# A change to a kernel

A Trainium2 kernel in raw Bass. Each change is traced through the code before it is run; then its result is given, and at the end why.

## The inputs

From the reference program:

~~~python
kernel_name = 'mk_gnn_ffn_d1_gnn_r32_2bf8f6'
~~~

The reference program's inputs, by name, type and shape:

~~~text
x: float32 [50000, 768]
src: int32 [25000]
dst: int32 [25000]
L0_gnn_W: float32 [64, 64]
L0_gnn_attn_l: float32 [1, 12, 64]
L0_gnn_attn_r: float32 [1, 12, 64]
L0_gnn_W_res: float32 [64, 64]
L0_ffn_moe0_W1: float32 [768, 96]
L0_ffn_moe0_b1: float32 [96]
L0_ffn_moe0_W2: float32 [96, 768]
L0_ffn_moe0_b2: float32 [768]
L0_ffn_A1_W: float32 [5, 768, 96]
L0_ffn_A1_b: float32 [5, 96]
L0_ffn_A2_W: float32 [5, 96, 768]
L0_ffn_A2_b: float32 [5, 768]
L0_ffn_G_W: float32 [6, 768, 2]
L0_ffn_mids: int32 [64]
~~~

## The kernel

This version passes the check below. Parts that the changes do not touch are left out, as marked.

~~~python
import numpy as np
import concourse.bass as bass
from concourse import mybir
from contextlib import ExitStack
N_NODES = 50000
N_EDGES = 25000
D = 768
HEADS = 12
DH = D // HEADS
HID = 96
NCLS = 6
NEXP = 5
P = 128
NC = D // P
HC = P // DH
PAIR = 2
U = 28
XR = 14
GR = 7
NT = -(-N_NODES // (P * U)) * U
NQ = NT // PAIR
NP = NT * P
G = 7
BODY = 2 * G
EC = -(-N_EDGES // (P * BODY)) * BODY
NG = EC // G
NB = EC // BODY
EP = EC * P
HG = G * HEADS
EH = EC // 2
FTW = P + HC
PAD_NODE = NP - 1
NO_ROW = 1 << 20
BIG = 1e30
EPS = 1e-5
N_MEMSETS = 10
SLOPE = 0.2
L_NORM = 8
L_FT = 9
L_E = 10
L_SUM = 20
L_AGG = 21
L_BASE = 3
L_RES = 4
L_Y = 5
L_SQ = 6
L_N2 = 9
L_T2 = 10
L_UP = 11
L_DOWN = 14
L_OUT = 15
L_XT = 3
L_ST = 20
GT0 = [[0, 1, 0, 0, 1, 0], [0, 1, 0, 0, 0, 1], [0, 0, 1, 0, 1, 0],
       [0, 0, 1, 0, 0, 1], [0, 0, 0, 1, 1, 0], [0, 0, 0, 1, 0, 1]]
PAIRS = [[(j - 1, k - 1) for j in range(1, 6) for k in range(1, 6) if j != k and g[j] and g[k]] for g in GT0]
def turns(eng, n, drain):
    yield 0
    yield 1
    with eng.Fori(2, n) as b:
        yield b
    for b in range(drain):
        yield n + b
def settle(eng):
    eng.nop(nofuse=True)
def exists(t, n):
    return not isinstance(t, int) or 0 <= t < n
def at_least(eng, sem, value):
    if not isinstance(value, int) or value > 0:
        eng.wait_ge(sem, value)
def gnn_ffn_kernel(nc, x, x_cols, edges, dst_next, dst_prev, dst_ends, chunk_base, sel_heads,
# ... lines 72 to 74 left out
    i32 = mybir.dt.int32
    ALU = mybir.AluOpType
    ACT = mybir.ActivationFunctionType
    AX = mybir.AxisListType
    ds = bass.ds
    with ExitStack() as ctx:
        def sb(name, shape, dt=f32):
            return ctx.enter_context(nc.sbuf_tensor(name, shape, dt))
        def sem(name):
            return ctx.enter_context(nc.semaphore(name))
        agg_d = nc.dram_tensor("agg_scratch", [EP, D], f32).ap()
        tab_d = nc.dram_tensor("tab_scratch", [HG, NG, 4], f32).ap()
        row_d = nc.dram_tensor("row_scratch", [NP, 1], i32).ap()
        cls_d = nc.dram_tensor("cls_scratch", [NCLS, D], f32).ap()
        arena = sb("arena", [P, 42920])
        def part(lo, *shape, rows=P):
            size = 1
            for s in shape:
                size *= s
            flat = arena[0:rows, lo:lo + size]
            if len(shape) == 2:
                return flat.rearrange("p (a b) -> p a b", b=shape[1])
            if len(shape) == 3:
                return flat.rearrange("p (a b c) -> p a b c", b=shape[1], c=shape[2])
            return flat
# ... lines 100 to 117 left out
        row_i = part(16128, 2, EC).bitcast(i32)
        row_f = part(16520, 2, EC)
        eq_f = part(16912, EC)
        sel_sb = part(17108, D, rows=HEADS)
        tb = part(17876, EC, 4, rows=HEADS)
        link = part(18660, EC, rows=HEADS)
        g_f = part(18856, EC, rows=HEADS)
        coef_b = part(19052, 2, 4, EC)
        fix_t = part(20620, 2, EC)
        chain_d = part(21012, 2, EC)
        chain_o = part(21504, 2, EC + 1)
        chain_m = part(21900, 2, EC)
        o_last = part(22292, 2, D, rows=EH)
        o_first = part(23828, 2, D, rows=EH)
        fix_rows = part(25364, 2, D, rows=EH)
        pens = part(34216, 2, EC, rows=HEADS)
        m_run = part(34608, EC + 1, rows=HEADS)
        t_run = part(34806, EC + 1, rows=HEADS)
        gap = part(35004, 4, EC, rows=HEADS)
        coef = part(35788, 4, EC, rows=HEADS)
# ... lines 138 to 144 left out
        ident = sb("ident", [P, P])
# ... lines 146 to 150 left out
        ones = sb("ones", [P, P])
# ... lines 152 to 161 left out
        e_all = sb("e_all", [P, EC + G, 4], i32)
        e_slot = sb("e_slot", [P, 2, G, 4], i32)
        dstbf = sb("dstbf", [P, EC])
# ... lines 165 to 182 left out
        tab = sb("tab", [HG, NG, 4])
        cb_sb = sb("cb_sb", [EH, 2])
        idx_f = sb("idx_f", [EH, 2])
        idx_i = sb("idx_i", [EH, 2], i32)
# ... lines 187 to 201 left out
        ps = ctx.enter_context(nc.psum_tensor("ps", [P, 8, 512], f32))
        def pair(n):
            return ps[:, 2 * n:2 * n + 2, :].rearrange("p a b -> p (a b)")[:, 0:D]
# ... lines 205 to 215 left out
        d_rowinit = sem("d_rowinit")
        s_eqf = sem("s_eqf")
        s_cnt = sem("s_cnt")
        s_idx = sem("s_idx")
# ... lines 220 to 222 left out
        d_scat = [sem(f"d_scat{u}") for u in range(2)]
        s_bn = sem("s_bn")
        s_ag = sem("s_ag")
# ... lines 226 to 234 left out
        s_txd = sem("s_txd")
# ... lines 236 to 239 left out
        s_ecol = sem("s_ecol")
# ... lines 241 to 251 left out
        s_tab = sem("s_tab")
# ... lines 253 to 258 left out
        s_eo = sem("s_eo")
        d_agg = [sem(f"d_agg{u}") for u in range(G)]
        d_tab = sem("d_tab")
        l_tab = sem("l_tab")
        d_last = sem("d_last")
        d_first = sem("d_first")
        s_gap = sem("s_gap")
        s_gexp = sem("s_gexp")
        s_coef = sem("s_coef")
        s_ftr = sem("s_ftr")
        s_cfe = sem("s_cfe")
        s_fixt = sem("s_fixt")
        s_ftb = sem("s_ftb")
        s_frow = sem("s_frow")
        d_fix = sem("d_fix")
        l_fix = sem("l_fix")
# ... lines 275 to 317 left out
        NCONST = 10
        VW = 2 * HEADS + 2
        OFF = 2 * HEADS
        block = ctx.enter_context(nc.Block())
        @block.sync
        def _(sp):
            sp.dma_start(ident[:], eye).then_inc(l_const, 16)
            sp.dma_start(w_dup[:, 0:DH], w_gnn).then_inc(l_const, 16)
            sp.dma_start(w_dup[:, DH:P], w_gnn).then_inc(l_const, 16)
            sp.dma_start(attn_sb[:], attn).then_inc(l_const, 16)
            sp.dma_start(wgv[:, :, 0:P], w_gnn_bd[:, None, :].to_broadcast([P, NC, P])).then_inc(l_const, 16)
            sp.dma_start(wr_bd[:], w_res_bd).then_inc(l_const, 16)
            sp.dma_start(w1_sb[:], w1.rearrange("(c p) h -> p c h", p=P)).then_inc(l_const, 16)
# ... lines 331 to 334 left out
            sp.dma_start(a1b_sb[:], a1b).then_inc(l_cls, 16)
            sp.dma_start(cb_sb[:], chunk_base).then_inc(l_fix, 16)
            sp.wait_ge(s_rowinit, 1)
            sp.dma_start(row_d.rearrange("(p n) o -> p (n o)", p=P), row_init).then_inc(d_rowinit, 16)
            for b in turns(sp, NB, 2):
                for i in range(BODY):
                    co_ = BODY * b + i - L_AGG
                    if exists(co_, EC):
                        v = (i - L_AGG) % G
                        sp.wait_ge(s_eo, co_ + 1)
                        sp.dma_start(agg_v[ds(co_, 1)].rearrange("a p d -> p (a d)"), agg_ring[:, v, :])\
                            .then_inc(d_agg[v], 16)
            sp.wait_ge(s_ecol, EC)
            sp.wait_ge(s_txd, EC)
            sp.wait_ge(s_ag, 2 * EC)
            sp.dma_start(row_i, dst_ends.rearrange("(o n) e -> o n e", o=1).to_broadcast([P, 2, EC])).then_inc(l_fix, 16)
            sp.dma_start(sel_sb, sel_heads).then_inc(l_fix, 16)
            sp.wait_ge(s_tab, NG)
            sp.dma_start(tab_d, tab[:]).then_inc(d_tab, 16)
            sp.wait_ge(d_tab, 16)
            for k in range(G):
                sp.dma_start(tb.rearrange("h (g k) n -> h g k n", k=G)[:, :, k, :],
                             tab_d[k * HEADS:(k + 1) * HEADS]).then_inc(l_tab, 16)
            for u in range(G):
                sp.wait_ge(d_agg[u], 16 * (EC // G))
            sp.dma_start(o_last, tail_v[:, :, P - 1, :]).then_inc(d_last, 16)
            for u in range(2):
                sp.wait_ge(d_scat[u], 16 * (EC // 2))
# ... lines 363 to 412 left out
        def _(pool):
            pool.wait_ge(d_rowinit, 16)
            for b in turns(pool, NB, 1):
                for i in range(BODY):
                    c = BODY * b + i
                    k = i % G
                    if exists(c, EC):
# ... lines 420 to 425 left out
                        pool.indirect_dma_start(xs_ring[:, i, :], None, x,
                                                bass.IndirectOffsetOnAxis(e_slot[:, e, k, 0:1], 0)).then_inc(d_ge[i], 16)
                        pool.indirect_dma_start(xd_ring[:, i, :], None, x,
                                                bass.IndirectOffsetOnAxis(e_slot[:, e, k, 1:2], 0)).then_inc(d_ge[i], 16)
                        pool.indirect_dma_start(row_d, bass.IndirectOffsetOnAxis(e_slot[:, e, k, 2:3], 0),
                                                e_slot[:, e, k, 3:4], None, bounds_check=NP - 1, oob_is_err=False)\
                            .then_inc(d_scat[e], 16)
# ... lines 433 to 438 left out
            for u in range(G):
                pool.wait_ge(d_agg[u], 16 * (EC // G))
            pool.wait_ge(s_idx, 1)
            for n in range(2):
                pool.indirect_dma_start(o_first[:, n, :], None, agg_d,
                                        bass.IndirectOffsetOnAxis(idx_i[:, n:n + 1], 0)).then_inc(d_first, 16)
            pool.wait_ge(s_frow, NC)
            pool.wait_ge(d_last, 16)
            pool.wait_ge(d_first, 32)
            for n in range(2):
                pool.indirect_dma_start(agg_d, bass.IndirectOffsetOnAxis(idx_i[:, n:n + 1], 0),
                                        fix_rows[:, n, :], None).then_inc(d_fix, 16)
            pool.wait_ge(d_fix, 32)
            for b in turns(pool, NT // U, 1):
                for u in range(U):
# ... lines 454 to 467 left out
                    if exists(ty, NT):
# ... lines 469 to 474 left out
                        pool.tensor_scalar(n2[:, v % 2, :], y_ring[:, v, :], nm_n[:, w, k:k + 1],
                                           r_n[:, w, PAIR + k:PAIR + k + 1], ALU.add, ALU.mult).then_inc(s_n2, 1)
                    if exists(tb_, NT):
                        v = (u - L_BASE) % XR
                        g = (u - L_BASE) % GR
                        pool.wait_ge(d_x[v // PAIR], 32 * (2 * b + (u - L_BASE) // XR + 1))
                        pool.wait_ge(s_base, tb_ + 1)
                        settle(pool)
                        pool.indirect_dma_start(g_ring[:, g, :], None, agg_d,
                                                bass.IndirectOffsetOnAxis(nrow[:, v:v + 1], 0),
                                                bounds_check=EP - 1, oob_is_err=False).then_inc(d_g[g], 16)
                    q = b * (U // PAIR) + u // PAIR
                    if u % PAIR == 0 and exists(q - 1, NQ + 3):
# ... lines 488 to 492 left out
        def _(act):
            act.dma_start(e_all[:], edges).then_inc(l_edges, 16)
            act.dma_start(dstp, dst_prev).then_inc(l_edges, 16)
            act.dma_start(dstn, dst_next).then_inc(l_edges, 16)
# ... lines 497 to 527 left out
            act.wait_ge(s_gap, 1)
            nc.scalar.activation(gap, gap, ACT.Exp).then_inc(s_gexp, 1)
            for j in range(NC):
                w = j % 2
                act.wait_ge(s_ftr, j + 1)
                at_least(act, s_fixt, j - 1)
                nc.scalar.activation(coef_b[:, w, :, :].rearrange("p (a b) e -> p a b e", a=2),
                                     ps[:, 2 * w:2 * w + 2, 0:2 * EC].rearrange("p a (b e) -> p a b e", e=EC),
                                     ACT.Copy).then_inc(s_cfe, 1)
                act.wait_ge(s_ftb, j + 1)
                nc.scalar.activation(fix_rows[:, :, j * P:(j + 1) * P],
                                     ps[0:EH, 6 + w, 0:2 * P].rearrange("p (n f) -> p n f", n=2), ACT.Copy)\
                    .then_inc(s_frow, 1)
            for b in turns(act, NT // U, 1):
                for u in range(U):
                    t = b * U + u
                    th = b * (U // PAIR) + (u - L_UP - 2) // PAIR
                    if (u - L_UP) % PAIR == 0 and exists(th, NQ):
# ... lines 546 to 550 left out
                        at_least(act, s_down, PAIR * th - PAIR)
                        nc.scalar.activation(h_hi[0:HID, v, :], ps[0:HID, 6 + v, 0:PAIR * P], ACT.Copy).then_inc(s_hhi, 1)
                    ts = t - 1
                    if u % PAIR == 0 and exists(ts, NT):
# ... lines 555 to 596 left out
        def _(pe):
            pe.wait_ge(l_const, 16 * NCONST)
            pe.wait_ge(s_memset, N_MEMSETS)
            nc.tensor.matmul(ps[:, 0, 0:2 * HEADS], w_dup, attn_sb[:], start=True, stop=True).then_inc(s_attn, 1)
            pe.wait_ge(s_v, 4)
            for c in range(NC):
                last = nc.tensor.matmul(ps[:, 1, 0:2 * HEADS], ones[:], v_sb[:, OFF * c:OFF * c + OFF],
                                        start=(c == 0), stop=(c == NC - 1))
            last.then_inc(s_sv, 1)
            nc.tensor.matmul(ps[:, 2, 0:P], ones[:], wr_bd[:], start=True, stop=True).then_inc(s_csr, 1)
            pe.wait_ge(s_v, 5)
            pe.wait_ge(s_wgv, 3)
            def transposes(dst, src, done):
                for c in range(NC):
                    last = nc.tensor.transpose(dst[:, c * P:(c + 1) * P], src[:, c * P:(c + 1) * P], ident[:])
                last.then_inc(done, 1)
# ... lines 613 to 665 left out
            pe.wait_ge(s_eqf, 1)
            for n in range(2):
                last = nc.tensor.matmul(ps[0:EH, 6, n:n + 1], eq_f[:, n * EH:(n + 1) * EH], ones[:, 0:1],
                                        start=True, stop=True)
            last.then_inc(s_cnt, 1)
            pe.wait_ge(s_coef, 1)
            pe.wait_ge(l_fix, 48)
            pe.wait_ge(d_last, 16)
            pe.wait_ge(d_first, 32)
            pe.wait_ge(s_eo, EC)
            pe.wait_ge(s_idx, 1)
            for j in range(NC):
                w = j % 2
                f = slice(j * P, (j + 1) * P)
                at_least(pe, s_fixt, j - 1)
                for a in range(4):
                    nc.tensor.matmul(ps[:, 2 * w + a // 2, a % 2 * EC:(a % 2 + 1) * EC], sel_sb[:, f], coef[:, a, :],
                                     start=True, stop=True)
                for n in range(2):
                    nc.tensor.transpose(ps[:, 4 + w, n * EH:(n + 1) * EH], o_last[:, n, f], ident[0:EH, 0:EH])
                for n in range(2):
                    last = nc.tensor.transpose(ps[:, 4 + w, EC + n * EH:EC + (n + 1) * EH], o_first[:, n, f],
                                               ident[0:EH, 0:EH])
                last.then_inc(s_ftr, 1)
                jb = j - 1
                if jb >= 0:
                    pe.wait_ge(s_fixt, jb + 1)
                    at_least(pe, s_frow, jb - 1)
                    for n in range(2):
                        last = nc.tensor.transpose(ps[0:EH, 6 + jb % 2, n * P:(n + 1) * P],
                                                   fix_t[:, jb % 2, n * EH:(n + 1) * EH], ident[:])
                    last.then_inc(s_ftb, 1)
            pe.wait_ge(s_fixt, NC)
            pe.wait_ge(s_frow, NC - 2)
            for n in range(2):
                last = nc.tensor.transpose(ps[0:EH, 6 + (NC - 1) % 2, n * P:(n + 1) * P],
                                           fix_t[:, (NC - 1) % 2, n * EH:(n + 1) * EH], ident[:])
            last.then_inc(s_ftb, 1)
            pe.wait_ge(s_frow, NC)
# ... lines 705 to 765 left out
        def _(dve):
            done = [0]
            def link_up(ins):
                done[0] += 1
                ins.then_inc(s_dve, 1)
                dve.wait_ge(s_dve, done[0])
            V = nc.vector
# ... lines 773 to 812 left out
            link_up(V.tensor_copy(w2_hi[:], w2_sb))
            V.tensor_tensor(w2_lo[:], w2_sb, w2_hi[:].bitcast(f32), ALU.subtract).then_inc(s_wgv, 1)
            dve.wait_ge(s_csr, 1)
            V.tensor_copy(csr[:], ps[:, 2, 0:P])
            V.tensor_scalar(csr_neg[:], ps[:, 2, 0:P], -1.0, None, ALU.mult).then_inc(s_wgv, 1)
            def per_head(a):
                return a.rearrange("p (n h) -> p n h", h=HC)
            for b in turns(dve, NB, 2):
                for i in range(BODY):
# ... lines 822 to 824 left out
                    if (i + 6) % G == 0 and exists(ge, NG):
                        q = (i + 6) // G
                        at_least(dve, d_scat[q % 2], 16 * G * (b + q // 2))
                        V.tensor_copy(e_slot[:, q % 2, :, :].rearrange("p a b -> p (a b)"),
                                      e_all[:, ds(G * ge, G), :].rearrange("p a b -> p (a b)")).then_inc(s_es, 1)
                    gv = 2 * b + (i - 7) // G
                    if k == 0 and exists(gv, NG):
                        w = (i - 7) // G % 2
                        dve.wait_ge(s_ag, 2 * G * (gv + 1))
                        V.tensor_scalar(ve_a[:, w, :].rearrange("p (g n) -> p g n", n=2), mvs[:, w, :, 1:4:2],
                                        EPS, None, ALU.add).then_inc(s_ve, 1)
                    gn = 2 * b + (i - 8) // G
                    if k == 1 and exists(gn, NG):
# ... lines 838 to 846 left out
                        V.tensor_copy(same_x[:, w, :].rearrange("p (g h) -> p g h", h=HEADS),
                                      same_f[:, ds(G * gn, G)][:, :, None].to_broadcast([P, G, HEADS])).then_inc(s_dsl, 1)
                    cm = c - L_SUM
                    if exists(cm, EC):
# ... lines 851 to 855 left out
                        V.tensor_tensor(msg, msg,
                                        per_head(alpha[:, w, j * HEADS:(j + 1) * HEADS])[:, :, :, None]
                                        .to_broadcast([P, NC, HC, DH]), ALU.mult).then_inc(s_msg, 1)
                    ca = c - L_AGG
                    if exists(ca, EC):
# ... lines 861 to 865 left out
                        V.scalar_tensor_tensor(agg_ring[:, j, :].rearrange("p (c f) -> p c f", f=P),
                                               csr[:, None, :].to_broadcast([P, NC, P]), nmd_b[:, w, j:j + 1],
                                               pair(2).rearrange("p (c f) -> p c f", f=P), ALU.mult, ALU.add)\
                            .then_inc(s_eo, 1)
                    ce = c - L_E
                    if exists(ce, EC):
# ... lines 872 to 928 left out
                    if exists(c, EC):
# ... lines 930 to 938 left out
                        for side in range(2):
                            settle(dve)
                            V.bn_aggr(mvs[:, w, j, 2 * side:2 * side + 2],
                                      bn_a[:, i % 2, side, :, :].rearrange("p a b -> p (a b)")).then_inc(s_ag, 1)
            dve.wait_ge(l_fix, 48)
            link_up(V.tensor_copy(row_f, row_i))
            V.tensor_tensor(eq_f, dstbf[:], row_f[:, 0, :], ALU.is_equal).then_inc(s_eqf, 1)
            link_up(V.memset(link, 0.0))
            link_up(V.tensor_tensor(link[:, 1:EC], row_f[0:HEADS, 0, 1:EC], row_f[0:HEADS, 1, 0:EC - 1], ALU.is_equal))
            link_up(V.tensor_tensor(g_f, row_f[0:HEADS, 0, :], row_f[0:HEADS, 1, :], ALU.is_equal))
            link_up(V.tensor_tensor(g_f, g_f, link, ALU.mult))
            link_up(V.tensor_scalar(pens[:, 0, :], g_f, 1.0, BIG, ALU.subtract, ALU.mult))
            link_up(V.tensor_scalar(pens[:, 1, :], link, 1.0, BIG, ALU.subtract, ALU.mult))
            link_up(V.memset(m_run, 0.0))
            link_up(V.memset(t_run, 1.0))
            dve.wait_ge(s_cnt, 1)
            link_up(V.tensor_tensor(idx_f[:], ps[0:EH, 6, 0:2], cb_sb[:], ALU.add))
            V.tensor_copy(idx_i[:], idx_f[:]).then_inc(s_idx, 1)
            dve.wait_ge(l_tab, 16 * G)
            m_f, m_l, s_f, s_l = (tb[:, :, n] for n in range(4))
            m_old, m_new = m_run[:, 0:EC], m_run[:, 1:EC + 1]
            t_old, t_new = t_run[:, 0:EC], t_run[:, 1:EC + 1]
            link_up(V.tensor_tensor_scan(m_new, pens[:, 0, :], m_l, -BIG, ALU.add, ALU.max))
            link_up(V.tensor_tensor(gap[:, 0, :], m_old, m_new, ALU.subtract))
            link_up(V.tensor_tensor(gap[:, 1, :], m_l, m_new, ALU.subtract))
            link_up(V.tensor_tensor(gap[:, 2, :], m_old, pens[:, 1, :], ALU.add))
            link_up(V.tensor_tensor(coef[:, 0, :], gap[:, 2, :], m_f, ALU.max))
            link_up(V.tensor_tensor(gap[:, 2, :], m_old, coef[:, 0, :], ALU.subtract))
            link_up(V.tensor_tensor(gap[:, 3, :], m_f, coef[:, 0, :], ALU.subtract))
            V.tensor_scalar(gap, gap, 0.0, -100.0, ALU.min, ALU.max).then_inc(s_gap, 1)
            dve.wait_ge(s_gexp, 1)
            link_up(V.tensor_tensor(gap[:, 0, :], gap[:, 0, :], g_f, ALU.mult))
            link_up(V.tensor_tensor(gap[:, 1, :], gap[:, 1, :], s_l, ALU.mult))
            link_up(V.tensor_tensor(gap[:, 2, :], gap[:, 2, :], link, ALU.mult))
            link_up(V.tensor_tensor(gap[:, 3, :], gap[:, 3, :], s_f, ALU.mult))
            link_up(V.tensor_tensor_scan(t_new, gap[:, 0, :], gap[:, 1, :], 0.0, ALU.mult, ALU.add))
            link_up(V.tensor_tensor(gap[:, 0:4:2, :], gap[:, 0:4:2, :], t_old[:, None, :].to_broadcast([HEADS, 2, EC]),
                                    ALU.mult))
            link_up(V.reciprocal(coef[:, 0, :], t_new))
            link_up(V.tensor_tensor(coef[:, 2, :], gap[:, 2, :], gap[:, 3, :], ALU.add))
            link_up(V.reciprocal(coef[:, 2, :], coef[:, 2, :]))
            link_up(V.tensor_tensor(coef[:, 1, :], gap[:, 1, :], coef[:, 0, :], ALU.mult))
            link_up(V.tensor_tensor(coef[:, 0, :], gap[:, 0, :], coef[:, 0, :], ALU.mult))
            link_up(V.tensor_tensor(coef[:, 3, :], gap[:, 3, :], coef[:, 2, :], ALU.mult))
            link_up(V.tensor_tensor(coef[:, 2, :], gap[:, 2, :], coef[:, 2, :], ALU.mult))
            link_up(V.memset(chain_o, 0.0))
            V.memset(fix_t, 0.0).then_inc(s_coef, 1)
            for j in range(NC):
                w = j % 2
                dve.wait_ge(s_ftr, j + 1)
                dve.wait_ge(s_cfe, j + 1)
                link_up(V.tensor_tensor(chain_d[:, w, :], ps[:, 4 + w, 0:EC], coef_b[:, w, 1, :], ALU.mult))
                link_up(V.tensor_tensor_scan(chain_o[:, w, 1:EC + 1], coef_b[:, w, 0, :], chain_d[:, w, :], 0.0,
                                             ALU.mult, ALU.add))
                link_up(V.tensor_tensor(chain_m[:, w, :], ps[:, 4 + w, EC:2 * EC], coef_b[:, w, 3, :], ALU.mult))
                link_up(V.tensor_tensor(chain_d[:, w, :], chain_o[:, w, 0:EC], coef_b[:, w, 2, :], ALU.mult))
                at_least(dve, s_ftb, j - 1)
                V.tensor_tensor(fix_t[:, w, :], chain_m[:, w, :], chain_d[:, w, :], ALU.add).then_inc(s_fixt, 1)
            for u in range(G):
                dve.wait_ge(d_agg[u], 16 * (EC // G))
            dve.wait_ge(d_fix, 32)
            for b in turns(dve, NT // U, 1):
                for u in range(U):
                    t = b * U + u
                    to = t - L_OUT
                    if exists(to, NT):
                        v = (u - L_OUT) % XR
                        dve.wait_ge(s_down, to + 1)
                        if isinstance(b, int) and to < PAIR:
                            V.tensor_copy(cls_x[:, to, :], y_ring[0:NCLS // PAIR, v, :]).then_inc(s_clsx, 1)
                            dve.wait_ge(s_clsx, to + 1)
                        V.tensor_tensor(y_ring[:, v, :], y_ring[:, v, :], pair(2), ALU.add).then_inc(s_o, 1)
                    ty = t - L_Y
                    if exists(ty, NT):
# ... lines 1013 to 1091 left out
def kernel(x, src, dst, L0_gnn_W, L0_gnn_attn_l, L0_gnn_attn_r, L0_gnn_W_res, L0_ffn_moe0_W1, L0_ffn_moe0_b1,
# ... lines 1093 to 1096 left out
    def rows(a, n, fill):
        a = np.asarray(a)
        return np.concatenate([a, np.full((n - a.shape[0],) + a.shape[1:], fill, a.dtype)])
    def block_diagonal(w):
        out = np.zeros((P, P), w.dtype)
        for i in range(HC):
            out[i * DH:(i + 1) * DH, i * DH:(i + 1) * DH] = w.T
        return out
# ... lines 1105 to 1137 left out
    for name, a in arrays.items():
        a = np.ascontiguousarray(a)
        sent[f"in_{name}"] = a
        args.append(nc.dram_tensor(f"in_{name}", a.shape, mybir.dt.from_np(a.dtype), kind="ExternalInput").ap())
    args.append(nc.dram_tensor("out", (NP, D), mybir.dt.float32, kind="ExternalOutput").ap())
# ... lines 1143 to 1146 left out
~~~

## The check

Each version is built for the chip and then run in the instruction-level simulator with its race detector on. The run must end, and the outputs must be finite and agree with the reference within bounds. A version can fail by a data race, a semaphore race, a deadlock, NaN or inf, wrong values, a read of memory that it has not written, or a refusal by the build. The simulator fills memory that was never written with NaN and refuses most reads of bytes that still belong to an earlier tile. The race detector takes semaphore waits and drains, with what follows from them, as order. Queue order serves between TensorE's matmuls and transposes, except in the row-tile case below; on another engine it does not order a compute instruction's write after an earlier compute instruction's read, whatever the distance. It also counts as data races, when nothing orders them, two engines on one PSUM bank and 32-partition quadrant, reads included; two matmuls from different row tiles of one tiling mode into one bank and quadrant; and two Pool instructions in which different Q7 cores both read or both write the same 16 partitions, the cores being counted from each operand's start partition. A wait on an engine's compute instruction covers its earlier compute instructions. Most reads of SBUF or PSUM bytes last written under another tensor's name are refused, padding included.

## Change 1, to the kernel above

~~~diff
--- before.py
+++ after.py
@@ -86,7 +86,7 @@
         tab_d = nc.dram_tensor("tab_scratch", [HG, NG, 4], f32).ap()
         row_d = nc.dram_tensor("row_scratch", [NP, 1], i32).ap()
         cls_d = nc.dram_tensor("cls_scratch", [NCLS, D], f32).ap()
-        arena = sb("arena", [P, 42920])
+        arena = sb("arena", [P, 44480])
         def part(lo, *shape, rows=P):
             size = 1
             for s in shape:
@@ -115,26 +115,24 @@
         a1_sb = part(0, NC, NEXP, HID)
         a2_sb = part(2880, NEXP, D, rows=HID + 1)
         co = part(6720, 3, D, rows=NCLS)
-        row_i = part(16128, 2, EC).bitcast(i32)
-        row_f = part(16520, 2, EC)
-        eq_f = part(16912, EC)
-        sel_sb = part(17108, D, rows=HEADS)
         tb = part(17876, EC, 4, rows=HEADS)
-        link = part(18660, EC, rows=HEADS)
-        g_f = part(18856, EC, rows=HEADS)
-        coef_b = part(19052, 2, 4, EC)
-        fix_t = part(20620, 2, EC)
-        chain_d = part(21012, 2, EC)
-        chain_o = part(21504, 2, EC + 1)
-        chain_m = part(21900, 2, EC)
+        gap = part(19052, 4, EC, rows=HEADS)
+        coef = part(19836, 4, EC, rows=HEADS)
+        m_run = part(20620, EC + 1, rows=HEADS)
+        t_run = part(20817, EC + 1, rows=HEADS)
+        coef_t = part(21020, 2, 3, HEADS, rows=EH)
         o_last = part(22292, 2, D, rows=EH)
         o_first = part(23828, 2, D, rows=EH)
         fix_rows = part(25364, 2, D, rows=EH)
-        pens = part(34216, 2, EC, rows=HEADS)
-        m_run = part(34608, EC + 1, rows=HEADS)
-        t_run = part(34806, EC + 1, rows=HEADS)
-        gap = part(35004, 4, EC, rows=HEADS)
-        coef = part(35788, 4, EC, rows=HEADS)
+        chain_o = part(27000, NC, EC + 1)
+        keep_b = part(28200, NC, EC)
+        sel_sb = part(42920, D, rows=HEADS)
+        link = part(43688, EC, rows=HEADS)
+        g_f = part(43884, EC, rows=HEADS)
+        pens = part(44080, 2, EC, rows=HEADS)
+        row_i = part(23600, 2, EC).bitcast(i32)
+        row_f = part(24000, 2, EC)
+        eq_f = part(24400, EC)
         w2_sb = part(21504, D, rows=HID + 1)
         w_dup = part(22272, P, rows=DH)
         dstp = part(22400, EC).bitcast(i32)
@@ -221,6 +219,7 @@
         s_es = sem("s_es")
         d_ge = [sem(f"d_ge{u}") for u in range(BODY)]
         d_scat = [sem(f"d_scat{u}") for u in range(2)]
+        d_scat_first = sem("d_scat_first")
         s_bn = sem("s_bn")
         s_ag = sem("s_ag")
         s_ve = sem("s_ve")
@@ -265,8 +264,13 @@
         s_gap = sem("s_gap")
         s_gexp = sem("s_gexp")
         s_coef = sem("s_coef")
+        s_ctp = sem("s_ctp")
+        s_cte = sem("s_cte")
+        s_olast = sem("s_olast")
+        s_keep = sem("s_keep")
+        s_keb = sem("s_keb")
+        s_ofirst = sem("s_ofirst")
         s_ftr = sem("s_ftr")
-        s_cfe = sem("s_cfe")
         s_fixt = sem("s_fixt")
         s_ftb = sem("s_ftb")
         s_frow = sem("s_frow")
@@ -334,6 +338,8 @@
             sp.dma_start(gw_sb[:], gw.rearrange("(c p) g -> p c g", p=P)).then_inc(l_cls, 16)
             sp.dma_start(a1b_sb[:], a1b).then_inc(l_cls, 16)
             sp.dma_start(cb_sb[:], chunk_base).then_inc(l_fix, 16)
+            sp.dma_start(row_i, dst_ends.rearrange("(o n) e -> o n e", o=1).to_broadcast([P, 2, EC])).then_inc(l_fix, 16)
+            sp.dma_start(sel_sb, sel_heads).then_inc(l_fix, 16)
             sp.wait_ge(s_rowinit, 1)
             sp.dma_start(row_d.rearrange("(p n) o -> p (n o)", p=P), row_init).then_inc(d_rowinit, 16)
             for b in turns(sp, NB, 2):
@@ -344,22 +350,12 @@
                         sp.wait_ge(s_eo, co_ + 1)
                         sp.dma_start(agg_v[ds(co_, 1)].rearrange("a p d -> p (a d)"), agg_ring[:, v, :])\
                             .then_inc(d_agg[v], 16)
-            sp.wait_ge(s_ecol, EC)
-            sp.wait_ge(s_txd, EC)
-            sp.wait_ge(s_ag, 2 * EC)
-            sp.dma_start(row_i, dst_ends.rearrange("(o n) e -> o n e", o=1).to_broadcast([P, 2, EC])).then_inc(l_fix, 16)
-            sp.dma_start(sel_sb, sel_heads).then_inc(l_fix, 16)
-            sp.wait_ge(s_tab, NG)
-            sp.dma_start(tab_d, tab[:]).then_inc(d_tab, 16)
-            sp.wait_ge(d_tab, 16)
-            for k in range(G):
-                sp.dma_start(tb.rearrange("h (g k) n -> h g k n", k=G)[:, :, k, :],
-                             tab_d[k * HEADS:(k + 1) * HEADS]).then_inc(l_tab, 16)
             for u in range(G):
                 sp.wait_ge(d_agg[u], 16 * (EC // G))
             sp.dma_start(o_last, tail_v[:, :, P - 1, :]).then_inc(d_last, 16)
-            for u in range(2):
-                sp.wait_ge(d_scat[u], 16 * (EC // 2))
+            sp.wait_ge(d_scat_first, 16 * G)
+            sp.wait_ge(d_scat[0], 16 * (EC // 2 - G))
+            sp.wait_ge(d_scat[1], 16 * (EC // 2))
             for b in turns(sp, NT // U, 1):
                 for u in range(U):
                     t = b * U + u
@@ -411,7 +407,6 @@
             sp.wait_ge(d_cls, 16)
         @block.gpsimd
         def _(pool):
-            pool.wait_ge(d_rowinit, 16)
             for b in turns(pool, NB, 1):
                 for i in range(BODY):
                     c = BODY * b + i
@@ -427,9 +422,16 @@
                                                 bass.IndirectOffsetOnAxis(e_slot[:, e, k, 0:1], 0)).then_inc(d_ge[i], 16)
                         pool.indirect_dma_start(xd_ring[:, i, :], None, x,
                                                 bass.IndirectOffsetOnAxis(e_slot[:, e, k, 1:2], 0)).then_inc(d_ge[i], 16)
-                        pool.indirect_dma_start(row_d, bass.IndirectOffsetOnAxis(e_slot[:, e, k, 2:3], 0),
-                                                e_slot[:, e, k, 3:4], None, bounds_check=NP - 1, oob_is_err=False)\
-                            .then_inc(d_scat[e], 16)
+                        if isinstance(b, int) and c == G:
+                            pool.wait_ge(d_rowinit, 16)
+                        if isinstance(b, int) and BODY <= c < BODY + G:
+                            pool.indirect_dma_start(row_d, bass.IndirectOffsetOnAxis(e_all[:, i, 2:3], 0),
+                                                    e_all[:, i, 3:4], None, bounds_check=NP - 1, oob_is_err=False)\
+                                .then_inc(d_scat_first, 16)
+                        if not isinstance(b, int) or c >= G:
+                            pool.indirect_dma_start(row_d, bass.IndirectOffsetOnAxis(e_slot[:, e, k, 2:3], 0),
+                                                    e_slot[:, e, k, 3:4], None, bounds_check=NP - 1, oob_is_err=False)\
+                                .then_inc(d_scat[e], 16)
                     gp = 2 * b + (i - 10) // G
                     if k == 10 % G and exists(gp, NG):
                         w = (i - 10) // G % 2
@@ -442,13 +444,16 @@
             for n in range(2):
                 pool.indirect_dma_start(o_first[:, n, :], None, agg_d,
                                         bass.IndirectOffsetOnAxis(idx_i[:, n:n + 1], 0)).then_inc(d_first, 16)
-            pool.wait_ge(s_frow, NC)
-            pool.wait_ge(d_last, 16)
             pool.wait_ge(d_first, 32)
+            pool.wait_ge(s_cte, 1)
+            pool.tensor_tensor(o_first.rearrange("p n (h d) -> p n h d", h=HEADS),
+                               o_first.rearrange("p n (h d) -> p n h d", h=HEADS),
+                               coef_t[:, :, 2, :][:, :, :, None].to_broadcast([EH, 2, HEADS, DH]), ALU.mult)\
+                .then_inc(s_ofirst, 1)
             for n in range(2):
+                pool.wait_ge(s_frow, n + 1)
                 pool.indirect_dma_start(agg_d, bass.IndirectOffsetOnAxis(idx_i[:, n:n + 1], 0),
                                         fix_rows[:, n, :], None).then_inc(d_fix, 16)
-            pool.wait_ge(d_fix, 32)
             for b in turns(pool, NT // U, 1):
                 for u in range(U):
                     t = b * U + u
@@ -479,6 +484,8 @@
                         g = (u - L_BASE) % GR
                         pool.wait_ge(d_x[v // PAIR], 32 * (2 * b + (u - L_BASE) // XR + 1))
                         pool.wait_ge(s_base, tb_ + 1)
+                        if isinstance(b, int) and tb_ == 0:
+                            pool.wait_ge(d_fix, 32)
                         settle(pool)
                         pool.indirect_dma_start(g_ring[:, g, :], None, agg_d,
                                                 bass.IndirectOffsetOnAxis(nrow[:, v:v + 1], 0),
@@ -525,19 +532,19 @@
                         at_least(act, s_sum, cf - BODY + 1)
                         nc.scalar.activation(ft_ring[:, vf, :, :].rearrange("p (a b) w -> p a b w", a=2), ft_ps, ACT.Copy)\
                             .then_inc(s_eft, 1)
+            act.wait_ge(s_tab, NG)
+            act.dma_start(tab_d, tab[:]).then_inc(d_tab, 16)
+            act.wait_ge(s_txd, EC)
+            act.wait_ge(s_ag, 2 * EC)
+            act.wait_ge(d_tab, 16)
+            for k in range(G):
+                act.dma_start(tb.rearrange("h (g k) n -> h g k n", k=G)[:, :, k, :],
+                              tab_d[k * HEADS:(k + 1) * HEADS]).then_inc(l_tab, 16)
             act.wait_ge(s_gap, 1)
             nc.scalar.activation(gap, gap, ACT.Exp).then_inc(s_gexp, 1)
-            for j in range(NC):
-                w = j % 2
-                act.wait_ge(s_ftr, j + 1)
-                at_least(act, s_fixt, j - 1)
-                nc.scalar.activation(coef_b[:, w, :, :].rearrange("p (a b) e -> p a b e", a=2),
-                                     ps[:, 2 * w:2 * w + 2, 0:2 * EC].rearrange("p a (b e) -> p a b e", e=EC),
-                                     ACT.Copy).then_inc(s_cfe, 1)
-                act.wait_ge(s_ftb, j + 1)
-                nc.scalar.activation(fix_rows[:, :, j * P:(j + 1) * P],
-                                     ps[0:EH, 6 + w, 0:2 * P].rearrange("p (n f) -> p n f", n=2), ACT.Copy)\
-                    .then_inc(s_frow, 1)
+            act.wait_ge(s_keep, 1)
+            nc.scalar.activation(keep_b.rearrange("p (a b) e -> p a b e", b=2),
+                                 ps[:, 3:6, 0:2 * EC].rearrange("p a (b e) -> p a b e", e=EC), ACT.Copy).then_inc(s_keb, 1)
             for b in turns(act, NT // U, 1):
                 for u in range(U):
                     t = b * U + u
@@ -606,6 +613,11 @@
             nc.tensor.matmul(ps[:, 2, 0:P], ones[:], wr_bd[:], start=True, stop=True).then_inc(s_csr, 1)
             pe.wait_ge(s_v, 5)
             pe.wait_ge(s_wgv, 3)
+            pe.wait_ge(s_eqf, 1)
+            for n in range(2):
+                last = nc.tensor.matmul(ps[0:EH, 6, n:n + 1], eq_f[:, n * EH:(n + 1) * EH], ones[:, 0:1],
+                                        start=True, stop=True)
+            last.then_inc(s_cnt, 1)
             def transposes(dst, src, done):
                 for c in range(NC):
                     last = nc.tensor.transpose(dst[:, c * P:(c + 1) * P], src[:, c * P:(c + 1) * P], ident[:])
@@ -663,45 +675,30 @@
                             last = nc.tensor.matmul(ps[:, 6, 0:HEADS], xd_t[:, vf % 2, n * P:(n + 1) * P],
                                                     v2c[:, n, :], start=(n == 0), stop=(n == NC - 1))
                         last.then_inc(s_sc, 1)
-            pe.wait_ge(s_eqf, 1)
+            pe.wait_ge(s_coef, 1)
+            for a in range(3):
+                for n in range(2):
+                    last = nc.tensor.transpose(ps[0:EH, 7, (3 * n + a) * HEADS:(3 * n + a + 1) * HEADS],
+                                               coef[:, a + 1, n * EH:(n + 1) * EH], ident[0:HEADS, 0:HEADS])
+            last.then_inc(s_ctp, 1)
+            pe.wait_ge(l_fix, 48)
+            pe.wait_ge(s_eo, EC)
+            for j in range(NC):
+                last = nc.tensor.matmul(ps[:, 3 + j // 2, j % 2 * EC:(j % 2 + 1) * EC], sel_sb[:, j * P:(j + 1) * P],
+                                        coef[:, 0, :], start=True, stop=True)
+            last.then_inc(s_keep, 1)
+            pe.wait_ge(s_olast, 1)
+            for j in range(NC):
+                for n in range(2):
+                    last = nc.tensor.transpose(ps[:, j // 2, j % 2 * EC + n * EH:j % 2 * EC + (n + 1) * EH],
+                                               o_last[:, n, j * P:(j + 1) * P], ident[0:EH, 0:EH])
+                last.then_inc(s_ftr, 1)
             for n in range(2):
-                last = nc.tensor.matmul(ps[0:EH, 6, n:n + 1], eq_f[:, n * EH:(n + 1) * EH], ones[:, 0:1],
-                                        start=True, stop=True)
-            last.then_inc(s_cnt, 1)
-            pe.wait_ge(s_coef, 1)
-            pe.wait_ge(l_fix, 48)
-            pe.wait_ge(d_last, 16)
-            pe.wait_ge(d_first, 32)
-            pe.wait_ge(s_eo, EC)
-            pe.wait_ge(s_idx, 1)
-            for j in range(NC):
-                w = j % 2
-                f = slice(j * P, (j + 1) * P)
-                at_least(pe, s_fixt, j - 1)
-                for a in range(4):
-                    nc.tensor.matmul(ps[:, 2 * w + a // 2, a % 2 * EC:(a % 2 + 1) * EC], sel_sb[:, f], coef[:, a, :],
-                                     start=True, stop=True)
-                for n in range(2):
-                    nc.tensor.transpose(ps[:, 4 + w, n * EH:(n + 1) * EH], o_last[:, n, f], ident[0:EH, 0:EH])
-                for n in range(2):
-                    last = nc.tensor.transpose(ps[:, 4 + w, EC + n * EH:EC + (n + 1) * EH], o_first[:, n, f],
-                                               ident[0:EH, 0:EH])
-                last.then_inc(s_ftr, 1)
-                jb = j - 1
-                if jb >= 0:
-                    pe.wait_ge(s_fixt, jb + 1)
-                    at_least(pe, s_frow, jb - 1)
-                    for n in range(2):
-                        last = nc.tensor.transpose(ps[0:EH, 6 + jb % 2, n * P:(n + 1) * P],
-                                                   fix_t[:, jb % 2, n * EH:(n + 1) * EH], ident[:])
-                    last.then_inc(s_ftb, 1)
-            pe.wait_ge(s_fixt, NC)
-            pe.wait_ge(s_frow, NC - 2)
-            for n in range(2):
-                last = nc.tensor.transpose(ps[0:EH, 6 + (NC - 1) % 2, n * P:(n + 1) * P],
-                                           fix_t[:, (NC - 1) % 2, n * EH:(n + 1) * EH], ident[:])
-            last.then_inc(s_ftb, 1)
-            pe.wait_ge(s_frow, NC)
+                for j in range(NC):
+                    pe.wait_ge(s_fixt, NC if n else j + 1)
+                    last = nc.tensor.transpose(ps[0:EH, 6 + j // 4 if n == 0 else j // 4, j % 4 * P:(j % 4 + 1) * P],
+                                               chain_o[:, j, n * EH:(n + 1) * EH], ident[:])
+                last.then_inc(s_ftb, 1)
             for b in turns(pe, NT // U, 1):
                 for u in range(U):
                     t = b * U + u
@@ -824,7 +821,7 @@
                     ge = 2 * b + (i + 6) // G
                     if (i + 6) % G == 0 and exists(ge, NG):
                         q = (i + 6) // G
-                        at_least(dve, d_scat[q % 2], 16 * G * (b + q // 2))
+                        at_least(dve, d_scat[q % 2], 16 * G * b)
                         V.tensor_copy(e_slot[:, q % 2, :, :].rearrange("p a b -> p (a b)"),
                                       e_all[:, ds(G * ge, G), :].rearrange("p a b -> p (a b)")).then_inc(s_es, 1)
                     gv = 2 * b + (i - 7) // G
@@ -833,6 +830,20 @@
                         dve.wait_ge(s_ag, 2 * G * (gv + 1))
                         V.tensor_scalar(ve_a[:, w, :].rearrange("p (g n) -> p g n", n=2), mvs[:, w, :, 1:4:2],
                                         EPS, None, ALU.add).then_inc(s_ve, 1)
+                    if isinstance(b, int) and c == 8:
+                        dve.wait_ge(l_fix, 48)
+                        link_up(V.tensor_copy(row_f, row_i))
+                        V.tensor_tensor(eq_f, dstbf[:], row_f[:, 0, :], ALU.is_equal).then_inc(s_eqf, 1)
+                        link_up(V.memset(link, 0.0))
+                        link_up(V.tensor_tensor(link[:, 1:EC], row_f[0:HEADS, 0, 1:EC], row_f[0:HEADS, 1, 0:EC - 1],
+                                                ALU.is_equal))
+                        link_up(V.tensor_tensor(g_f, row_f[0:HEADS, 0, :], row_f[0:HEADS, 1, :], ALU.is_equal))
+                        link_up(V.tensor_tensor(g_f, g_f, link, ALU.mult))
+                        link_up(V.tensor_scalar(pens[:, 0, :], g_f, 1.0, BIG, ALU.subtract, ALU.mult))
+                        link_up(V.tensor_scalar(pens[:, 1, :], link, 1.0, BIG, ALU.subtract, ALU.mult))
+                        dve.wait_ge(s_cnt, 1)
+                        link_up(V.tensor_tensor(idx_f[:], ps[0:EH, 6, 0:2], cb_sb[:], ALU.add))
+                        V.tensor_copy(idx_i[:], idx_f[:]).then_inc(s_idx, 1)
                     gn = 2 * b + (i - 8) // G
                     if k == 1 and exists(gn, NG):
                         w = (i - 8) // G % 2
@@ -856,6 +867,39 @@
                         V.tensor_tensor(msg, msg,
                                         per_head(alpha[:, w, j * HEADS:(j + 1) * HEADS])[:, :, :, None]
                                         .to_broadcast([P, NC, HC, DH]), ALU.mult).then_inc(s_msg, 1)
+                    if isinstance(b, int) and c == EC + 16:
+                        m_f, m_l, s_f, s_l = (tb[:, :, n] for n in range(4))
+                        m_old, m_new = m_run[:, 0:EC], m_run[:, 1:EC + 1]
+                        t_old, t_new = t_run[:, 0:EC], t_run[:, 1:EC + 1]
+                        link_up(V.memset(m_run, 0.0))
+                        link_up(V.memset(t_run, 1.0))
+                        dve.wait_ge(l_tab, 16 * G)
+                        link_up(V.tensor_tensor_scan(m_new, pens[:, 0, :], m_l, -BIG, ALU.add, ALU.max))
+                        link_up(V.tensor_tensor(gap[:, 0, :], m_old, m_new, ALU.subtract))
+                        link_up(V.tensor_tensor(gap[:, 1, :], m_l, m_new, ALU.subtract))
+                        link_up(V.tensor_tensor(gap[:, 2, :], m_old, pens[:, 1, :], ALU.add))
+                        link_up(V.tensor_tensor(coef[:, 0, :], gap[:, 2, :], m_f, ALU.max))
+                        link_up(V.tensor_tensor(gap[:, 2, :], m_old, coef[:, 0, :], ALU.subtract))
+                        link_up(V.tensor_tensor(gap[:, 3, :], m_f, coef[:, 0, :], ALU.subtract))
+                        V.tensor_scalar(gap, gap, 0.0, -100.0, ALU.min, ALU.max).then_inc(s_gap, 1)
+                    if isinstance(b, int) and c == EC + 18:
+                        dve.wait_ge(s_gexp, 1)
+                        link_up(V.tensor_tensor(gap[:, 0, :], gap[:, 0, :], g_f, ALU.mult))
+                        link_up(V.tensor_tensor(gap[:, 1, :], gap[:, 1, :], s_l, ALU.mult))
+                        link_up(V.tensor_tensor(gap[:, 2, :], gap[:, 2, :], link, ALU.mult))
+                        link_up(V.tensor_tensor(gap[:, 3, :], gap[:, 3, :], s_f, ALU.mult))
+                        link_up(V.tensor_tensor_scan(t_new, gap[:, 0, :], gap[:, 1, :], 0.0, ALU.mult, ALU.add))
+                        link_up(V.tensor_tensor(gap[:, 0:4:2, :], gap[:, 0:4:2, :],
+                                                t_old[:, None, :].to_broadcast([HEADS, 2, EC]), ALU.mult))
+                        link_up(V.reciprocal(coef[:, 0, :], t_new))
+                        link_up(V.tensor_tensor(coef[:, 1, :], gap[:, 1, :], coef[:, 0, :], ALU.mult))
+                    if isinstance(b, int) and c == EC + 19:
+                        link_up(V.tensor_tensor(coef[:, 2, :], gap[:, 2, :], gap[:, 3, :], ALU.add))
+                        link_up(V.reciprocal(coef[:, 2, :], coef[:, 2, :]))
+                        link_up(V.tensor_tensor(coef[:, 0, :], gap[:, 0, :], coef[:, 0, :], ALU.mult))
+                        link_up(V.tensor_tensor(coef[:, 3, :], gap[:, 3, :], coef[:, 2, :], ALU.mult))
+                        link_up(V.tensor_tensor(coef[:, 2, :], gap[:, 2, :], coef[:, 2, :], ALU.mult))
+                        V.memset(chain_o[:, :, 0:1], 0.0).then_inc(s_coef, 1)
                     ca = c - L_AGG
                     if exists(ca, EC):
                         v = (i - L_AGG) % BODY
@@ -940,63 +984,31 @@
                             settle(dve)
                             V.bn_aggr(mvs[:, w, j, 2 * side:2 * side + 2],
                                       bn_a[:, i % 2, side, :, :].rearrange("p a b -> p (a b)")).then_inc(s_ag, 1)
-            dve.wait_ge(l_fix, 48)
-            link_up(V.tensor_copy(row_f, row_i))
-            V.tensor_tensor(eq_f, dstbf[:], row_f[:, 0, :], ALU.is_equal).then_inc(s_eqf, 1)
-            link_up(V.memset(link, 0.0))
-            link_up(V.tensor_tensor(link[:, 1:EC], row_f[0:HEADS, 0, 1:EC], row_f[0:HEADS, 1, 0:EC - 1], ALU.is_equal))
-            link_up(V.tensor_tensor(g_f, row_f[0:HEADS, 0, :], row_f[0:HEADS, 1, :], ALU.is_equal))
-            link_up(V.tensor_tensor(g_f, g_f, link, ALU.mult))
-            link_up(V.tensor_scalar(pens[:, 0, :], g_f, 1.0, BIG, ALU.subtract, ALU.mult))
-            link_up(V.tensor_scalar(pens[:, 1, :], link, 1.0, BIG, ALU.subtract, ALU.mult))
-            link_up(V.memset(m_run, 0.0))
-            link_up(V.memset(t_run, 1.0))
-            dve.wait_ge(s_cnt, 1)
-            link_up(V.tensor_tensor(idx_f[:], ps[0:EH, 6, 0:2], cb_sb[:], ALU.add))
-            V.tensor_copy(idx_i[:], idx_f[:]).then_inc(s_idx, 1)
-            dve.wait_ge(l_tab, 16 * G)
-            m_f, m_l, s_f, s_l = (tb[:, :, n] for n in range(4))
-            m_old, m_new = m_run[:, 0:EC], m_run[:, 1:EC + 1]
-            t_old, t_new = t_run[:, 0:EC], t_run[:, 1:EC + 1]
-            link_up(V.tensor_tensor_scan(m_new, pens[:, 0, :], m_l, -BIG, ALU.add, ALU.max))
-            link_up(V.tensor_tensor(gap[:, 0, :], m_old, m_new, ALU.subtract))
-            link_up(V.tensor_tensor(gap[:, 1, :], m_l, m_new, ALU.subtract))
-            link_up(V.tensor_tensor(gap[:, 2, :], m_old, pens[:, 1, :], ALU.add))
-            link_up(V.tensor_tensor(coef[:, 0, :], gap[:, 2, :], m_f, ALU.max))
-            link_up(V.tensor_tensor(gap[:, 2, :], m_old, coef[:, 0, :], ALU.subtract))
-            link_up(V.tensor_tensor(gap[:, 3, :], m_f, coef[:, 0, :], ALU.subtract))
-            V.tensor_scalar(gap, gap, 0.0, -100.0, ALU.min, ALU.max).then_inc(s_gap, 1)
-            dve.wait_ge(s_gexp, 1)
-            link_up(V.tensor_tensor(gap[:, 0, :], gap[:, 0, :], g_f, ALU.mult))
-            link_up(V.tensor_tensor(gap[:, 1, :], gap[:, 1, :], s_l, ALU.mult))
-            link_up(V.tensor_tensor(gap[:, 2, :], gap[:, 2, :], link, ALU.mult))
-            link_up(V.tensor_tensor(gap[:, 3, :], gap[:, 3, :], s_f, ALU.mult))
-            link_up(V.tensor_tensor_scan(t_new, gap[:, 0, :], gap[:, 1, :], 0.0, ALU.mult, ALU.add))
-            link_up(V.tensor_tensor(gap[:, 0:4:2, :], gap[:, 0:4:2, :], t_old[:, None, :].to_broadcast([HEADS, 2, EC]),
-                                    ALU.mult))
-            link_up(V.reciprocal(coef[:, 0, :], t_new))
-            link_up(V.tensor_tensor(coef[:, 2, :], gap[:, 2, :], gap[:, 3, :], ALU.add))
-            link_up(V.reciprocal(coef[:, 2, :], coef[:, 2, :]))
-            link_up(V.tensor_tensor(coef[:, 1, :], gap[:, 1, :], coef[:, 0, :], ALU.mult))
-            link_up(V.tensor_tensor(coef[:, 0, :], gap[:, 0, :], coef[:, 0, :], ALU.mult))
-            link_up(V.tensor_tensor(coef[:, 3, :], gap[:, 3, :], coef[:, 2, :], ALU.mult))
-            link_up(V.tensor_tensor(coef[:, 2, :], gap[:, 2, :], coef[:, 2, :], ALU.mult))
-            link_up(V.memset(chain_o, 0.0))
-            V.memset(fix_t, 0.0).then_inc(s_coef, 1)
+            coef_v = coef_t.rearrange("p n a h -> p (n a h)")
+            dve.wait_ge(s_ctp, 1)
+            V.tensor_copy(coef_v, ps[0:EH, 7, 0:6 * HEADS]).then_inc(s_cte, 1)
+            dve.wait_ge(s_cte, 1)
+            dve.wait_ge(d_last, 16)
+            V.tensor_tensor(o_last.rearrange("p n (h d) -> p n h d", h=HEADS),
+                            o_last.rearrange("p n (h d) -> p n h d", h=HEADS),
+                            coef_t[:, :, 0, :][:, :, :, None].to_broadcast([EH, 2, HEADS, DH]), ALU.mult)\
+                .then_inc(s_olast, 1)
             for j in range(NC):
-                w = j % 2
-                dve.wait_ge(s_ftr, j + 1)
-                dve.wait_ge(s_cfe, j + 1)
-                link_up(V.tensor_tensor(chain_d[:, w, :], ps[:, 4 + w, 0:EC], coef_b[:, w, 1, :], ALU.mult))
-                link_up(V.tensor_tensor_scan(chain_o[:, w, 1:EC + 1], coef_b[:, w, 0, :], chain_d[:, w, :], 0.0,
-                                             ALU.mult, ALU.add))
-                link_up(V.tensor_tensor(chain_m[:, w, :], ps[:, 4 + w, EC:2 * EC], coef_b[:, w, 3, :], ALU.mult))
-                link_up(V.tensor_tensor(chain_d[:, w, :], chain_o[:, w, 0:EC], coef_b[:, w, 2, :], ALU.mult))
-                at_least(dve, s_ftb, j - 1)
-                V.tensor_tensor(fix_t[:, w, :], chain_m[:, w, :], chain_d[:, w, :], ALU.add).then_inc(s_fixt, 1)
+                dve.wait_ge(s_ftr, 2 * (j // 2) + 2)
+                dve.wait_ge(s_keb, 1)
+                V.tensor_tensor_scan(chain_o[:, j, 1:EC + 1], keep_b[:, j, :],
+                                     ps[:, j // 2, j % 2 * EC:(j % 2 + 1) * EC], 0.0,
+                                     ALU.mult, ALU.add).then_inc(s_fixt, 1)
+            for n in range(2):
+                back = (pair(3) if n == 0 else pair(0))[0:EH, :]
+                dve.wait_ge(s_ftb, n + 1)
+                link_up(V.tensor_tensor(fix_rows[:, n, :].rearrange("p (h d) -> p h d", h=HEADS),
+                                        back.rearrange("p (h d) -> p h d", h=HEADS),
+                                        coef_t[:, n, 1, :][:, :, None].to_broadcast([EH, HEADS, DH]), ALU.mult))
+                dve.wait_ge(s_ofirst, 1)
+                V.tensor_tensor(fix_rows[:, n, :], fix_rows[:, n, :], o_first[:, n, :], ALU.add).then_inc(s_frow, 1)
             for u in range(G):
                 dve.wait_ge(d_agg[u], 16 * (EC // G))
-            dve.wait_ge(d_fix, 32)
             for b in turns(dve, NT // U, 1):
                 for u in range(U):
                     t = b * U + u
~~~

### Trace

1. Hunks in order. (a) `arena` grows 42920→44480 words; fix-up parts are moved; `coef_t`, `keep_b` are new; `fix_t`, `coef_b`, `chain_d`, `chain_m` are gone. (b) New semaphores; `s_cfe` gone. (c) SP loads `row_i`, `sel_sb` at the start; its table transfers are gone. (d) Pool: `d_rowinit` wait at c==7, chunks 0..6 scattered at c 14..20 through `d_scat_first`. (e) Pool multiplies `o_first`; `d_fix` wait moved. (f) ACT sends `tab`, loads `tb`, copies `keep_b`. (g) PE counts before its loop; new transposes in banks 7, 0-2, 6-7, 0-1, and new matmuls in banks 3-5. (h) DVE: `e_slot` wait changed; index work at c==8; coefficients at c==EC+16, +18, +19; new tail, final `d_fix` wait gone.

2. Constants: EC=196, EH=98, NG=28, NB=14. Parts in words: `tb` 17876-18660, `gap` 19052-19836, `coef` -20620, `m_run` -20817, `t_run` 20817-21014, `coef_t` 21020-21092, `o_last` 22292-23828, `o_first` -25364, `fix_rows` -26900, `chain_o` 27000-28182, `keep_b` 28200-29376, `sel_sb` 42920-43688, `link` -43884, `g_f` -44080, `pens` -44472. The end is below 44480. Of these parts, `row_i` 23600-23992, `row_f` 24000-24392 and `eq_f` 24400-24596 overlap only `o_last`/`o_first`, which are loaded after `d_agg`, long after c==8. The growth is 6240 bytes per partition; the total cannot be formed.

3. Is any scatter lost or counted wrongly? c 0..6: none. c 7..13: `d_scat[1]`. c 14..20 (b=1, an int): `e_all[:, i, 2:3]` with i 0..6 gives chunks 0..6 on `d_scat_first`, 7*16=112, and the regular scatter on `d_scat[0]`. Even groups 2..26 are 13*7=91 scatters = EC//2-G; the odd ones are 98. SP waits exactly these totals.

4. Can `e_slot` be overwritten too early? At i==8 of turn b, group 2b+2 replaces group 2b in slot 0; groups 2..2b have made 16*G*b on `d_scat[0]`. For b=0 there is no wait, yet gathers of group 0 read that slot. The stats block at the end of each DVE iteration consumes chunk c's gathers, whose `d_ge` waits are in left-out lines. At c==8 chunks 0..7 are past it, and group 0 has no scatter from the slot. At i==1, slot 1 needs groups 1..2b-1: 16*G*b, as before. `e_all` reaches Pool through DVE's `s_es`.

5. Does PE's `wait_ge(s_eqf, 1)` ahead of its loop deadlock? DVE reaches c==8 having done the two copies, `ve_a` at c==7 and stats of chunks 0..7. The lagged PE consumers use L_E=10, L_SUM=20, L_AGG=21, and gn at c==8 comes after the new block. Pool's first 14 gathers need no ring release visible in print. `l_fix` reaches 48 from three SP DMAs issued without a wait. DVE then waits `s_cnt`, which PE gives before the loop. No cycle is visible.

6. The count sits in bank 6 at columns 0:2, and PE's scores write `ps[:, 6, 0:HEADS]` in the loop. What orders the first score after DVE's read into `idx_f`? That needs the producer of `xd_t` and PE's waits, which are left out. If DVE evacuates chunk 0 at lag 8 it follows the block. It stays open, and so does whether ACT's early ring writes could reach `row_f`.

7. Late blocks: c=212, 214, 215 fall in b=15 (210..223), an int turn. `l_tab` at c==212 needs ACT past its loop. ACT's printed need is `s_sum` >= 182, produced from c=201. ACT then waits `s_txd`, `s_ag` (196, 392), both complete without c==212. DVE gives `s_gap`, ACT gives `s_gexp` before c==214, and `s_coef` comes at c==215. PE waits `s_coef` after its loop, whose last message comes from `cm`=195, placed before the EC+19 block. No ring of waits.

8. The coefficient algebra: at EC+18 `coef[0]`=1/t_new and `coef[1]`=gap1*coef0; at EC+19 `coef[0]` becomes gap0*coef0, and `coef[3]` is computed before `coef[2]` is overwritten. The values equal the old ones. `memset(chain_o[:, :, 0:1])` touches words 27000+197j. If these lie in a phase-one ring, its base is not printed; `s_eo`-side waits at c==214 already cover sums through chunk 193.

9. Coefficient transposes: column (3n+a)*12 holds `coef[a+1]` of half n, matching "p (n a h)". 72 columns in bank 7, 98 partitions. `s_ctp` orders the copy, and `s_cte` serves both the Pool and DVE readers. Indices 0, 1, 2 mean last, chain, first, as the old multiplications used them.

10. Keep: six matmuls into banks 3-5, at most 392 columns each, after `s_eo` EC so the `pair(2)` reads are over. ACT copies `ps[:, 3:6, 0:392]` as 3x2x196 to `keep_b`, after `s_keep`. Scaling `o_last` per chunk and head before transposing equals the old product with the broadcast coefficient.

11. Scans: PE puts j in bank j//2. DVE waits 2, 2, 4, 4, 6, 6 on `s_ftr`, so both column ranges of a bank are written before it is read. The scan has one PSUM input, `keep_b` being SBUF, which the Trainium skill's PSUM page requires of a VectorE instruction.

12. Back transposes: n=0 fills bank 6 with j 0..3 and bank 7 columns 0:256 with j 4, 5, which is `pair(3)` exactly; the old bank 7 read precedes `s_cte`. n=1 goes to banks 0, 1 after `s_fixt` NC, so the scans of those banks are finished. `chain_o[:, j, 0:196]` is the shifted chain with zero first. `s_ftb` n+1 precedes each read.

13. Output: fix_rows = back*coef2 + o_first*coef3. `link_up` orders the in-place add, `s_ofirst` the Pool product, and `s_frow` n+1 each scatter. Pool waits `d_fix` 32 at tb_==0, before the first phase-two gather of `agg_d`. The Pool product has only SBUF operands.

14. The removed `pe.wait_ge(s_frow, NC)`: DVE reads `pair(0)` for n=1 after `s_ftb` 2, while PE goes on to its phase-two turns. Is the first bank 0/1 write there held by anything from DVE? Those lines are left out. If it waits only on `d_x`, it races with that read. Likewise DVE no longer waits `d_fix`, so a phase-two DVE write into `fix_rows` would race with the scatter unless another wait orders it; ACT starts phase two while `keep_b` and `chain_o` are live. None of these can be decided from the print.

15. Weighing: counts, layouts, values and waits for the new path all close. The riskiest new accesses are DVE's reads of bank 6 at c==8 and of `pair(0)` at the end, where the waits of the next PE writers are unseen. The printed guards, `dve.wait_ge(s_ftr, 2 * (j // 2) + 2)` and `pe.wait_ge(s_fixt, NC if n else j + 1)`, close every visible bank sharing. The forecast is a pass; a failure would most likely be a PSUM or arena data race.

Verdict before the run: it passes the check (chance of passing: 64 in 100).

### Result

The version passed the check. It also gave the right result on a Trainium2 chip.

## Why change 1 passed

A near version failed with a data race:

~~~text
PsumBankConflict: PSUM bank conflict (core 0): DVE READ(ps) and the earlier PE WRITE(ps) both use PSUM bank 4, partitions 0-31, and nothing orders them: the earlier instruction is PE instruction #5424 and engine DVE is only synchronized with PE instructions through #5414.
Prior Instruction I-6880 :  PE Matmult out=[dt.float32@ps_set+2244:[[4096, 128], [1, 196]]] in=[dt.float32@arena_set+19836:[[44480, 12], [1, 196]], dt.float32@arena_set+43304:[[44480, 12], [1, 128]]] start_tensor_calc=True stop_tensor_calc=True tile_size=(32, 128) tile_position=(0, 0) 
[cut]
~~~

From that version to this one:

~~~diff
--- before.py
+++ after.py
@@ -683,4 +683,5 @@
             last.then_inc(s_ctp, 1)
             pe.wait_ge(l_fix, 48)
+            pe.wait_ge(s_eo, EC)
             for j in range(NC):
                 last = nc.tensor.matmul(ps[:, 3 + j // 2, j % 2 * EC:(j % 2 + 1) * EC], sel_sb[:, j * P:(j + 1) * P],
~~~

The tightest place is the PE tail. `s_coef` now comes from DVE inside its loop, at c == EC + 19 = 215. That block stands before the `ca = c - L_AGG` block of the same iteration, so two `scalar_tensor_tensor` reads of `pair(2)` (banks 4 and 5) are still to come: chunk 194 at c = 215 and chunk 195 at c = 216. The keep matmuls write `ps[:, 3 + j // 2, ...]`, banks 3 to 5. `pe.wait_ge(l_fix, 48)` does not help: its three DMAs are issued at the start, and DVE already waited for 48 at c == 8. Only `pe.wait_ge(s_eo, EC)` = 196 puts both reads before the matmuls.

The near version lacks exactly that line. Its message names a PE write at ps word 2244 = 4·512 + 196, with `coef` at 19836 and `sel_sb` at 43304 = 42920 + 3·128. This is the j = 3 keep matmul, in bank 4. The DVE read is named only as `ps`; as the one added wait, on `s_eo`, removes the fault, it is one of those two `pair(2)` reads.

The deciding rule is in the check and the PSUM page: two engines on one bank and quadrant need an order. The old kernel had the same wait, and its `s_coef` came after the whole DVE loop, which also protected it. The passing version gave the right result on the chip; the near version on a chip is not run.

The trace in hindsight. Step 10 decided it, with "after `s_eo` EC so the `pair(2)` reads are over". It did not work out that `s_coef` precedes the read of chunk 195, which is why the wait is needed.

Step 15 is false where it says the `s_ftr` and `s_fixt` guards "close every visible bank sharing". Neither orders the keep matmuls in banks 4 and 5 after DVE's `pair(2)` reads; `pe.wait_ge(s_eo, EC)` does.

Steps 4, 5, 6, 8 and 14 rested partly on left-out lines. The pass settles the doubts of 6, 8 and 14 for the checker: no race on bank 6, on `row_f`, on the `chain_o` memset, on `pair(0)` or on `fix_rows`. The lines that order them stay unseen.

To carry over. When a signal is moved from after a loop to inside it, list the reads that the signalling engine still makes after the increment, and check that each later writer of those PSUM banks has another wait covering the last of them.
